# Second edge pass of the L1 layer: how the rectified messages are split into two float32r parts, and which engines, semaphores and scratch buffers do it

A Trainium2 kernel in raw Bass, reviewed for correctness before it was run.

## The reference

~~~python
import numpy as np
import jax
import jax.numpy as jnp
def _softmax(x, axis=-1):
    return jax.nn.softmax(x, axis=axis)
def _gelu(x):
    return jax.nn.gelu(x, approximate=True)
def _silu(x):
    return jax.nn.silu(x)
def _sigmoid(x):
    return jax.nn.sigmoid(x)
def _layernorm(x, axis=-1, eps=1e-05):
    m = jnp.mean(x, axis=axis, keepdims=True)
    v = jnp.var(x, axis=axis, keepdims=True)
    return (x - m) / jnp.sqrt(v + eps)
def _scatter_add(tgt, idx, src, axis=0):
    return tgt.at[idx].add(src)
def _segment_sum(src, seg, n):
    return jax.ops.segment_sum(src, seg, n)
kernel_name = 'mk_gnn_resnorm_d4_gnn_r32_e615af'
def setup_inputs(seed: int=0):
    np.random.seed(seed)
    _w = jnp.asarray
    def _rec_inputs():
        import jax
        import jax.numpy as jnp
        _gk = jax.random.key(seed)
        x = -0.000202 + 1 * jax.random.normal(jax.random.fold_in(_gk, 1), (3125, 64), jnp.float32)
        _s = jax.random.randint(jax.random.fold_in(_gk, 2), (25000,), 0, 3125, jnp.int32)
        _d = jax.random.randint(jax.random.fold_in(_gk, 3), (25000,), 0, 3125, jnp.int32)
        _loop = jnp.arange(3125, dtype=jnp.int32)
        src = jnp.concatenate([_s, _d, _loop])
        dst = jnp.concatenate([_d, _s, _loop])
        _o = jnp.argsort(dst, stable=True)
        src = src[_o]
        dst = dst[_o]
        edge_attr_32 = 0.000196303 + 1.00016 * jax.random.normal(jax.random.fold_in(_gk, 12), (53125, 32), jnp.float32)
        edge_type_3 = jax.random.randint(jax.random.fold_in(_gk, 14), (53125,), 0, 3, jnp.int32)
        edge_weight = jax.random.uniform(jax.random.fold_in(_gk, 15), (53125,), jnp.float32, 0.0, 0.999998)
        return (x, src, dst, edge_attr_32, edge_type_3, edge_weight)
    x, src, dst, edge_attr_32, edge_type_3, edge_weight = _rec_inputs()
    def _L0_gnn_setup():
        import jax, jax.numpy as jnp
        import numpy as np
        N_NODES = 3125
        N_EDGES = 50000
        C = 64
        L = 3
        BN_EPS = 1e-05
        def _bn(h, g, b):
            return g * (h * (1.0 / np.sqrt(1.0 + BN_EPS))) + b
        key = jax.random.key(seed)
        ks = jax.random.split(key, 16)
        x = jax.random.normal(ks[0], (N_NODES, C), dtype=jnp.float32)
        edge_index = jax.random.randint(ks[1], (2, N_EDGES), 0, N_NODES, dtype=jnp.int32)
        s = 1.0 / np.sqrt(C)
        W1 = jax.random.normal(ks[2], (L, C, C), dtype=jnp.float32) * s
        b1 = jnp.zeros((L, C), dtype=jnp.float32)
        g1 = jnp.ones((L, C), dtype=jnp.float32)
        be1 = jnp.zeros((L, C), dtype=jnp.float32)
        W2 = jax.random.normal(ks[3], (L, C, C), dtype=jnp.float32) * s
        b2 = jnp.zeros((L, C), dtype=jnp.float32)
        g2 = jnp.ones((L, C), dtype=jnp.float32)
        be2 = jnp.zeros((L, C), dtype=jnp.float32)
        bn_g = jnp.ones((L, C), dtype=jnp.float32)
        bn_be = jnp.zeros((L, C), dtype=jnp.float32)
        eps = jnp.zeros((L,), dtype=jnp.float32)
        return {'x': x, 'edge_index': edge_index, 'eps': eps, 'W1': W1, 'b1': b1, 'g1': g1, 'be1': be1, 'W2': W2, 'b2': b2, 'g2': g2, 'be2': be2, 'bn_g': bn_g, 'bn_be': bn_be}
    _L0_gnn_all = _L0_gnn_setup()
    _L0_gnn_in = {k: v for k, v in _L0_gnn_all.items() if k in ('eps', 'W1', 'b1', 'g1', 'be1', 'W2', 'b2', 'g2', 'be2', 'bn_g', 'bn_be')}
    del _L0_gnn_all
    def _L1_gnn_setup():
        import jax, jax.numpy as jnp
        import numpy as np
        N_NODES = 50000
        N_EDGES = 25000
        F_X = 64
        F_E = 32
        H = 128
        F_OUT = 64
        def scatter_mean(vals, idx, num_segments):
            s = jax.ops.segment_sum(vals, idx, num_segments=num_segments)
            cnt = jax.ops.segment_sum(jnp.ones((vals.shape[0],), dtype=vals.dtype), idx, num_segments=num_segments)
            return s / jnp.maximum(cnt, 1.0)[:, None]
        key = jax.random.key(seed)
        ks = jax.random.split(key, 12)
        x = jax.random.normal(ks[0], (N_NODES, F_X), dtype=jnp.float32)
        edge_index = jax.random.randint(ks[1], (2, N_EDGES), 0, N_NODES)
        edge_attr = jax.random.normal(ks[2], (N_EDGES, F_E), dtype=jnp.float32)
        def lin(k, fan_in, fan_out):
            kw, kb = jax.random.split(k)
            bound = 1.0 / np.sqrt(fan_in)
            W = jax.random.uniform(kw, (fan_in, fan_out), minval=-bound, maxval=bound, dtype=jnp.float32)
            b = jax.random.uniform(kb, (fan_out,), minval=-bound, maxval=bound, dtype=jnp.float32)
            return (W, b)
        W1, b1 = lin(ks[3], F_X + F_E, H)
        W2, b2 = lin(ks[4], H, F_OUT)
        W3, b3 = lin(ks[5], F_X + F_OUT, H)
        W4, b4 = lin(ks[6], H, F_OUT)
        return {'x': x, 'edge_index': edge_index, 'edge_attr': edge_attr, 'W1': W1, 'b1': b1, 'W2': W2, 'b2': b2, 'W3': W3, 'b3': b3, 'W4': W4, 'b4': b4}
    _L1_gnn_all = _L1_gnn_setup()
    _L1_gnn_in = {k: v for k, v in _L1_gnn_all.items() if k in ('W1', 'b1', 'W2', 'b2', 'W3', 'b3', 'W4', 'b4')}
    del _L1_gnn_all
    def _L2_gnn_setup():
        import jax, jax.numpy as jnp
        import numpy as np
        N, E, D_IN, HEAD, HD = (3125, 50000, 64, 4, 16)
        REL = 64
        NEG_SLOPE = 0.01
        key = jax.random.key(seed)
        ks = jax.random.split(key, 8)
        init = lambda k, shape, fan: jax.random.normal(k, shape, jnp.float32) / np.sqrt(fan)
        return {'x': jax.random.normal(ks[0], (N, D_IN), jnp.float32), 'src': jax.random.randint(ks[1], (E,), 0, N), 'dst': jax.random.randint(ks[2], (E,), 0, N), 'Wl': init(ks[3], (D_IN, HEAD * HD), D_IN), 'bl': jnp.zeros((HEAD * HD,), jnp.float32), 'Wa': init(ks[4], (2 * HD, 1), 2 * HD), 'ba': jnp.zeros((1,), jnp.float32), 'Wd': init(ks[5], (D_IN, REL), D_IN), 'bd': jnp.zeros((REL,), jnp.float32), 'Wf': init(ks[6], (3 * REL, 1), 3 * REL), 'bf': jnp.zeros((1,), jnp.float32)}
    _L2_gnn_all = _L2_gnn_setup()
    _L2_gnn_in = {k: v for k, v in _L2_gnn_all.items() if k in ('Wl', 'bl', 'Wa', 'ba', 'Wd', 'bd', 'Wf', 'bf')}
    del _L2_gnn_all
    def _L3_gnn_setup():
        import jax, jax.numpy as jnp
        import numpy as np
        N_NODES = 50000
        N_EDGES = 25000
        D = 64
        N_REL = 3
        BN_EPS = 1e-05
        key = jax.random.key(seed)
        ks = jax.random.split(key, 6)
        h = jax.random.normal(ks[0], (N_NODES, D), dtype=jnp.float32)
        src = jax.random.randint(ks[1], (N_EDGES,), 0, N_NODES, dtype=jnp.int32)
        dst = jax.random.randint(ks[2], (N_EDGES,), 0, N_NODES, dtype=jnp.int32)
        rel_type = jax.random.randint(ks[3], (N_EDGES,), 0, N_REL, dtype=jnp.int32)
        norm = jax.random.uniform(ks[4], (N_EDGES,), dtype=jnp.float32)
        weight = jax.random.normal(ks[5], (N_REL, D, D), dtype=jnp.float32) * (2.0 / D) ** 0.5
        gamma = jnp.ones((D,), dtype=jnp.float32)
        beta = jnp.zeros((D,), dtype=jnp.float32)
        return {'h': h, 'src': src, 'dst': dst, 'rel_type': rel_type, 'norm': norm, 'weight': weight, 'gamma': gamma, 'beta': beta}
    _L3_gnn_all = _L3_gnn_setup()
    _L3_gnn_in = {k: v for k, v in _L3_gnn_all.items() if k in ('weight', 'gamma', 'beta')}
    del _L3_gnn_all
    return {'x': x, 'src': src, 'dst': dst, 'edge_attr_32': edge_attr_32, 'edge_type_3': edge_type_3, 'edge_weight': edge_weight, 'L0_gnn_eps': _L0_gnn_in['eps'], 'L0_gnn_W1': _L0_gnn_in['W1'], 'L0_gnn_b1': _L0_gnn_in['b1'], 'L0_gnn_g1': _L0_gnn_in['g1'], 'L0_gnn_be1': _L0_gnn_in['be1'], 'L0_gnn_W2': _L0_gnn_in['W2'], 'L0_gnn_b2': _L0_gnn_in['b2'], 'L0_gnn_g2': _L0_gnn_in['g2'], 'L0_gnn_be2': _L0_gnn_in['be2'], 'L0_gnn_bn_g': _L0_gnn_in['bn_g'], 'L0_gnn_bn_be': _L0_gnn_in['bn_be'], 'L1_gnn_W1': _L1_gnn_in['W1'], 'L1_gnn_b1': _L1_gnn_in['b1'], 'L1_gnn_W2': _L1_gnn_in['W2'], 'L1_gnn_b2': _L1_gnn_in['b2'], 'L1_gnn_W3': _L1_gnn_in['W3'], 'L1_gnn_b3': _L1_gnn_in['b3'], 'L1_gnn_W4': _L1_gnn_in['W4'], 'L1_gnn_b4': _L1_gnn_in['b4'], 'L2_gnn_Wl': _L2_gnn_in['Wl'], 'L2_gnn_bl': _L2_gnn_in['bl'], 'L2_gnn_Wa': _L2_gnn_in['Wa'], 'L2_gnn_ba': _L2_gnn_in['ba'], 'L2_gnn_Wd': _L2_gnn_in['Wd'], 'L2_gnn_bd': _L2_gnn_in['bd'], 'L2_gnn_Wf': _L2_gnn_in['Wf'], 'L2_gnn_bf': _L2_gnn_in['bf'], 'L3_gnn_weight': _L3_gnn_in['weight'], 'L3_gnn_gamma': _L3_gnn_in['gamma'], 'L3_gnn_beta': _L3_gnn_in['beta']}
def reference(x, src, dst, edge_attr_32, edge_type_3, edge_weight, L0_gnn_eps, L0_gnn_W1, L0_gnn_b1, L0_gnn_g1, L0_gnn_be1, L0_gnn_W2, L0_gnn_b2, L0_gnn_g2, L0_gnn_be2, L0_gnn_bn_g, L0_gnn_bn_be, L1_gnn_W1, L1_gnn_b1, L1_gnn_W2, L1_gnn_b2, L1_gnn_W3, L1_gnn_b3, L1_gnn_W4, L1_gnn_b4, L2_gnn_Wl, L2_gnn_bl, L2_gnn_Wa, L2_gnn_ba, L2_gnn_Wd, L2_gnn_bd, L2_gnn_Wf, L2_gnn_bf, L3_gnn_weight, L3_gnn_gamma, L3_gnn_beta):
    import jax
    import jax.numpy as jnp
    def _L0_gnn_ref(x, edge_index, eps, W1, b1, g1, be1, W2, b2, g2, be2, bn_g, bn_be):
        import jax, jax.numpy as jnp
        import numpy as np
        N_NODES = 3125
        N_EDGES = 50000
        C = 64
        L = 3
        BN_EPS = 1e-05
        def _bn(h, g, b):
            return g * (h * (1.0 / np.sqrt(1.0 + BN_EPS))) + b
        src, dst = (edge_index[0], edge_index[1])
        for i in range(L):
            agg = jax.ops.segment_sum(x[src], dst, num_segments=N_NODES)
            h = (1.0 + eps[i]) * x + agg
            h = jax.nn.relu(_bn(h @ W1[i] + b1[i], g1[i], be1[i]))
            h = jax.nn.relu(_bn(h @ W2[i] + b2[i], g2[i], be2[i]))
            x = _bn(h, bn_g[i], bn_be[i])
            if i < L - 1:
                x = jax.nn.relu(x)
        return x
    def _L1_gnn_ref(x, edge_index, edge_attr, W1, b1, W2, b2, W3, b3, W4, b4):
        import jax, jax.numpy as jnp
        import numpy as np
        N_NODES = 50000
        N_EDGES = 25000
        F_X = 64
        F_E = 32
        H = 128
        F_OUT = 64
        def scatter_mean(vals, idx, num_segments):
            s = jax.ops.segment_sum(vals, idx, num_segments=num_segments)
            cnt = jax.ops.segment_sum(jnp.ones((vals.shape[0],), dtype=vals.dtype), idx, num_segments=num_segments)
            return s / jnp.maximum(cnt, 1.0)[:, None]
        row, col = (edge_index[0], edge_index[1])
        h = jnp.concatenate([x[row], edge_attr], axis=1)
        h = jax.nn.relu(h @ W1 + b1)
        h = h @ W2 + b2
        agg = scatter_mean(h, col, x.shape[0])
        g = jnp.concatenate([x, agg], axis=1)
        g = jax.nn.relu(g @ W3 + b3)
        return g @ W4 + b4
    def _L2_gnn_ref(x, src, dst, Wl, bl, Wa, ba, Wd, bd, Wf, bf):
        import jax, jax.numpy as jnp
        import numpy as np
        N, E, D_IN, HEAD, HD = (3125, 50000, 64, 4, 16)
        REL = 64
        NEG_SLOPE = 0.01
        hx = x @ Wd + bd
        hs, hd_ = (hx[src], hx[dst])
        e = jnp.tanh(jnp.concatenate([hs, hd_, hs - hd_], axis=-1) @ Wf + bf)
        sign = jnp.sign(e)
        h = (x @ Wl + bl).reshape(N, HEAD, HD)
        sf = sign[:, :, None] * h[src]
        z = jnp.concatenate([sf, h[dst]], axis=-1)
        alpha = jax.nn.leaky_relu(jnp.squeeze(z @ Wa + ba, -1), NEG_SLOPE)
        amax = jax.ops.segment_max(alpha, dst, num_segments=N)
        amax = jnp.where(jnp.isfinite(amax), amax, 0.0)
        aexp = jnp.exp(alpha - amax[dst])
        denom = jax.ops.segment_sum(aexp, dst, num_segments=N)
        num = jax.ops.segment_sum(aexp[:, :, None] * sf, dst, num_segments=N)
        out = num / jnp.maximum(denom, 1e-16)[:, :, None]
        return out.reshape(N, HEAD * HD)
    def _L3_gnn_ref(h, src, dst, rel_type, norm, weight, gamma, beta):
        import jax, jax.numpy as jnp
        import numpy as np
        N_NODES = 50000
        N_EDGES = 25000
        D = 64
        N_REL = 3
        BN_EPS = 1e-05
        proj = jnp.einsum('nd,rdo->rno', h, weight)
        msg = proj[rel_type, src] * norm[:, None]
        Swh = jax.ops.segment_sum(msg, dst, num_segments=h.shape[0])
        mean = jnp.mean(h, axis=0)
        var = jnp.mean((h - mean) ** 2, axis=0)
        h_bn = (h - mean) * jax.lax.rsqrt(var + BN_EPS) * gamma + beta
        return jax.nn.relu(h_bn + Swh)
    edge_index = jnp.stack([src, dst])
    x = _layernorm(x + _L0_gnn_ref(x, edge_index, L0_gnn_eps, L0_gnn_W1, L0_gnn_b1, L0_gnn_g1, L0_gnn_be1, L0_gnn_W2, L0_gnn_b2, L0_gnn_g2, L0_gnn_be2, L0_gnn_bn_g, L0_gnn_bn_be), axis=-1)
    x = _layernorm(x + _L1_gnn_ref(x, edge_index, edge_attr_32, L1_gnn_W1, L1_gnn_b1, L1_gnn_W2, L1_gnn_b2, L1_gnn_W3, L1_gnn_b3, L1_gnn_W4, L1_gnn_b4), axis=-1)
    x = _layernorm(x + _L2_gnn_ref(x, src, dst, L2_gnn_Wl, L2_gnn_bl, L2_gnn_Wa, L2_gnn_ba, L2_gnn_Wd, L2_gnn_bd, L2_gnn_Wf, L2_gnn_bf), axis=-1)
    x = _layernorm(x + _L3_gnn_ref(x, src, dst, edge_type_3, edge_weight, L3_gnn_weight, L3_gnn_gamma, L3_gnn_beta), axis=-1)
    return x
_drawn_inputs = setup_inputs
def setup_inputs(seed=0):
    import zlib
    import numpy as np
    out = dict(_drawn_inputs(seed))
    spreads = {'L0_gnn_eps': (0.0, 0.597),
     'L0_gnn_b1': (0.0, 0.1),
     'L0_gnn_g1': (1.0, 0.2),
     'L0_gnn_be1': (0.0, 0.1),
     'L0_gnn_b2': (0.0, 0.1),
     'L0_gnn_g2': (1.0, 0.2),
     'L0_gnn_be2': (0.0, 0.1),
     'L0_gnn_bn_g': (1.0, 0.2),
     'L0_gnn_bn_be': (0.0, 0.1),
     'L2_gnn_bl': (0.0, 0.1),
     'L2_gnn_bd': (0.0, 0.1),
     'L3_gnn_gamma': (1.0, 0.2),
     'L3_gnn_beta': (0.0, 0.539)}
    factors = {'edge_attr_32': 3.594, 'L1_gnn_b1': 6.529, 'L1_gnn_b2': 3.251, 'L2_gnn_Wa': 4.845}
    for name, (base, spread) in spreads.items():
        noise = np.random.default_rng([zlib.crc32(name.encode()), seed]).standard_normal(out[name].shape)
        drawn = base * np.exp(spread * noise) if base else spread * noise
        out[name] = jnp.asarray(drawn.astype(out[name].dtype))
    for name, factor in factors.items():
        out[name] = (out[name] * factor).astype(out[name].dtype)
    return out
~~~

## The kernel before

This version passed the check below.

Parts that the change does not touch are left out, as marked.

~~~python
import math
from contextlib import ExitStack, contextmanager
import concourse.bass as bass
from concourse import mybir
from concourse.alu_op_type import AluOpType as ALU
F32 = mybir.dt.float32
I32 = mybir.dt.int32
BF16 = mybir.dt.bfloat16
F16 = mybir.dt.float16
F32R = mybir.dt.float32r
U16 = mybir.dt.uint16
ACT = mybir.ActivationFunctionType
AX = mybir.AxisListType.X
N = 3125
C = 64
E_EDGES = 53125
FE = 32
HID = 128
HEADS, HD = 4, 16
RELS = 3
TILE = 128
WIN = 32
NP_, NT = 125, 25
BANK = 512
STEP = BANK - WIN
NB = -(-N // STEP)
HALF = 8
BODY = 2 * HALF
T_GIVEN = -(-E_EDGES // (TILE * BODY)) * BODY
BLOCKS = -(-N // WIN)
T_SORTED = -(-(T_GIVEN + BLOCKS) // BODY) * BODY
CH = 4
NCH = -(-NT // CH)
ROW2 = C + 2 * HEADS + 2
FAR = 1 << 20
BIG = 1.0e30
NEG_SLOPE = 0.01
BN_C = 1.0 / (1.0 + 1e-05) ** 0.5
N_LOADS = 20
N_CONSTS = 13
ARENA = 35200
NA = 9
NH = 8
NE = 4
LOW_AT = 9464
ROUNDED = 6144
SLOTS = 128
SB = NT + 1
BLOCK_ROWS = SLOTS * SB
REC = 4 + FE
QUARTER = T_GIVEN // 4
CHUNK = 13
FIRST = 5
MAGIC = 12582912.0
RUNS = NT + 1
FIRST_PLACES = RUNS + NT + 1
PLACES = FIRST_PLACES + 1
TOTALS = 1
CELLS = TOTALS + NT + 1
SQUARED = N_CONSTS + NT // 5
DST_HOT = SQUARED + NT // 5
PIECES = 3
YP = PIECES * C + 4
# ... lines 64 to 88 left out
class Carver:
    def __init__(self, whole, at=0):
        self.whole, self.at = whole, at
    def __call__(self, shape, dt=F32):
        each = math.prod(shape[1:])
        words = -(-each * (2 if dt in (BF16, F16, U16) else 4) // 32) * 8
        got = self.whole[0:shape[0], self.at:self.at + words]
        self.at += words
        assert self.at <= self.whole.shape[1], self.at
        if dt != F32:
            got = got.bitcast(dt)
# ... lines 100 to 114 left out
def build(nc, I, out):
    def dram(name, shape, dt=F32):
        return nc.dram_tensor(name, shape, dt, kind="Internal").ap()
# ... lines 118 to 134 left out
    with ExitStack() as ctx:
        def sb(name, shape, dt=F32):
            return ctx.enter_context(nc.sbuf_tensor(name, shape, dt))
        TM = T_SORTED
# ... lines 139 to 164 left out
        agg = sb("agg", [128, N])
        y1 = sb("y1", [128, N + WIN])
        tabn = sb("tabn", [NP_, 2, CH * RELS * C])
        stat = sb("stat", [NP_, 4, NT])
        bnst = sb("bnst", [C, 8])
        bn_sum = sb("bn_sum", [C, NCH])
        ps = ctx.enter_context(nc.psum_tensor("ps", [128, 8 * BANK], F32))
# ... lines 172 to 180 left out
        with nc.sbuf_tensor("arena", [128, ARENA], F32) as arena:
# ... lines 182 to 199 left out
        oh_src, oh_dst = (rk([128, NT, T_GIVEN], BF16) for _ in range(2))
        rk1 = Carver(y1)
        run_f, run_i = rk1([NT, T_GIVEN + 1]), rk1([NT, T_GIVEN], I32)
        run16, pick = rk1([128, T_GIVEN], BF16), rk1([128, NT, 128], BF16)
# ... lines 204 to 221 left out
        attr_t = [[attr_t0[:, 0:4 * SLOTS], attr_t0[:, 4 * SLOTS:7 * SLOTS]],
                  [agg[:, N - 4 * SLOTS:N], y1[:, N - 3 * SLOTS:N]]]
        z_all = yn
        tail = Carver(arena, sh.at)
        z_raw = [tail([NP_, PIECES * C]) for _ in range(2)]
        y_rest = tail([NP_, CH, C])
        h_buf = [tail([C, CH * NP_]), tabn[0:C, 1, 0:CH * NP_]]
        ring = Carver(arena, rec_at)
        adj_in = [ring([128, NT, SLOTS], BF16) for _ in range(NA)]
        assert ring.at <= rest_at
        yp[1] = y1[0:NP_, 0:NT * YP // 2].bitcast(BF16).rearrange("p (i f) -> p i f", f=YP)
        adj_end = ring.at
        e1_at = Carver(arena, rec_at)
        px = e1_at([NP_, NT, PIECES, HID], BF16)
        hot_in = [e1_at([128, SB, 128], BF16) for _ in range(2)]
        assert e1_at.at == LOW_AT
        act_two = [rounded[:, k * 8 * HID:(k + 1) * 8 * HID].rearrange("p (k t h) -> p k t h", t=2, h=HID)
                   for k in range(4)]
        hot_e = [rounded[:, (32 + 4 * k) * HID:(36 + 4 * k) * HID].rearrange("p (k n) -> p k n", n=128)
                 for k in range(NE)]
        e1_at.at += ROUNDED
        assert e1_at.at <= rest_at
        e2_at = Carver(arena, rest_at)
        src_row = [e2_at([128, SB * SLOTS], F16) for _ in range(2)]
        e1_in0_at = e2_at.at
        e1_in = [e2_at([128, SB * HID]) for _ in range(2)]
        src_hot_at = e2_at.at
        src_hot = [e2_at([128, SB * SLOTS], BF16) for _ in range(2)]
        rcp_at = e2_at.at
        rcp_row = [e2_at([128, CH * NP_]) for _ in range(2)]
        p3_at = e2_at.at
        p3 = e2_at([NP_, NT, PIECES, ROW2], BF16)
        assert e2_at.at >= sh.at
        pre = [e2_at([128, 4 * HID]) for _ in range(2)]
        low_end, high_end = e1_at.at, e2_at.at
        pre.append(e2_at([128, 4 * HID]))
        both = [y1[0:NP_, (11 + k) * HID:(12 + k) * HID] for k in range(2)]
        ln1_sq = y1[0:NP_, 0:13 * C].rearrange("p (i f) -> p i f", f=C)
        px_rest = [y1[0:NP_, 13 * C + 4 * HID * k:13 * C + 4 * HID * (k + 1)] for k in range(2)]
        m_act = [y1[:, k * CH * NP_:(k + 1) * CH * NP_] for k in range(2)]
        ln_sq = y1[0:NP_, 2 * CH * NP_:2 * CH * NP_ + CH * C].rearrange("p (i f) -> p i f", f=C)
        between = Carver(arena, low_end)
        v_node = between([NP_, NT, HEADS])
        seg4 = [between([SB * HEADS, 256], BF16) for _ in range(2)]
        p3_left = between([NP_, CH, ROW2])
        assert between.at <= rest_at
        at1 = Carver(arena, rec_at)
        UW = C + HEADS + 1
        hot32 = [at1([128, 4, 128]) for _ in range(NH - 4)]
        hot_n = [at1([128, SB, 128], BF16) for _ in range(3)]
        hot_dt = [None] + [at1([128, SB * SLOTS], BF16) for _ in range(3)]
        huc = [at1([128, SB, UW])]
        assert at1.at <= low_end
        row_s, row_d = src_row
        at1 = Carver(arena, e1_in0_at)
        huc.append(at1([128, SB, UW]))
        hot32 += [at1([128, 4, 128]) for _ in range(2)]
        assert at1.at <= e1_in0_at + SB * HID
        at1 = Carver(arena, e1_in0_at + SB * HID)
        hot_st = [at1([128, SB * SLOTS], BF16)]
        hot_dt[0] = at1([128, SB * SLOTS], BF16)
        assert at1.at == src_hot_at
        ln3_sq = Carver(arena, at1.at)([NP_, NT, C])
        hot_st.append(at1([128, SB * SLOTS], BF16))
        huc.append(at1([128, SB, UW]))
        at_agg = Carver(agg)
        huc.append(at_agg([128, SB, UW]))
        hot32 += [at_agg([128, 4, 128]) for _ in range(2)]
        NK = SB * HEADS
        ROW = C + HEADS
        by_dst = at1([128, SB, HEADS + 1])
        z_in, z_th = at1([128, SB]), at1([128, SB])
        sign = [at1([128, SB]) for _ in range(4)]
# ... lines 295 to 301 left out
        w_exp, w_sgn = ([at1([128, HEADS, SB]) for _ in range(2)] for _ in range(2))
        at2 = Carver(y1)
        xmsg = [at2([128, HALF, ROW]) for _ in range(3)]
        PICK = PIECES * HEADS + 1
# ... lines 306 to 316 left out
        xrel = [rl([128, PIECES, HALF, C]) for _ in range(3)]
        h_bn = y1[0:NP_, 0:NT * C].rearrange("p (i f) -> p i f", f=C)
        old = Carver(arena)
        onehot = old([TILE, TM, WIN])
# ... lines 321 to 364 left out
        ohT4 = attr_buf[:, :].rearrange("p (s h n) -> p s h n", s=4, h=2)
        smax = y1[0:HEADS, :]
        vt = agg[0:HEADS, :]
        diag = work
# ... lines 369 to 371 left out
        START = ("rank_in", "padded", "params", "consts", "dve", "ranked", "counted", "flag", "filed0", "filed1")
        sems = {name: ctx.enter_context(nc.semaphore(name)) for name in START}
        by_branch = []
        branch_sems = {}
        def sem(name):
            if name in sems:
                return sems[name]
            if name not in branch_sems:
                if len(branch_sems) == len(by_branch):
                    by_branch.append(ctx.enter_context(nc.semaphore(f"branch{len(by_branch)}")))
# ... lines 382 to 390 left out
        PARTS = ((0, 16), (16, NT))
# ... lines 392 to 397 left out
        V, A, M = nc.vector, nc.scalar.activation, nc.tensor.matmul
# ... lines 399 to 437 left out
        def pool_start(pool):
            g = nc.gpsimd
            g.memset(padding, 0.0).then_inc(sem("consts"), 1)
            g.memset(ident[:, :], 0.0).then_inc(sem("consts"), 1)
# ... lines 442 to 457 left out
        def dve_min_max(dve, chain, E):
# ... lines 459 to 463 left out
            chain(V.tensor_reduce(base_f[0:E.ch, 0:E.nc], d, AX, ALU.min))
            chain(V.tensor_reduce(span[0:E.ch, 0:E.nc], near, AX, ALU.max))
            chain(V.tensor_tensor(span[0:E.ch, 0:E.nc], span[0:E.ch, 0:E.nc], base_f[0:E.ch, 0:E.nc],
                                  ALU.subtract))
            chain(V.tensor_scalar(base_f[0:E.ch, 0:E.nc], base_f[0:E.ch, 0:E.nc], float(N - 1), None,
                                  ALU.min))
            V.tensor_reduce(span[0:E.ch, 7:8], span[0:E.ch, 0:E.nc], AX, ALU.max)\
                .then_inc(sem("dve"), 1)
            chain.n += 1
# ... lines 473 to 489 left out
        def dve_folds(dve, chain):
# ... lines 491 to 500 left out
            chain(V.tensor_tensor(fpq[:, 1:2], prm[0:C, P_WF + 1:P_WF + 2], prm[0:C, P_WF + 2:P_WF + 3],
                                  ALU.subtract))
            for k, of in ((0, fold[:, 2:5, :].rearrange("p a b -> p (a b)")), (9, prm[0:C, P_BNB:P_BNB + 3])):
                n = of.shape[1]
# ... lines 505 to 512 left out
        def dve_rank(dve, chain):
# ... lines 514 to 545 left out
            chain(V.tensor_tensor(test, dst_r, dst_n, ALU.is_gt))
            chain(V.tensor_reduce(broken[:, 0:1], test, AX, ALU.max))
            chain(V.tensor_tensor(test, dst_r, dst_w, ALU.is_ge))
            chain(V.tensor_reduce(broken[:, 1:2], test, AX, ALU.max))
# ... lines 550 to 561 left out
            chain(V.tensor_tensor(test[0:NT, 0:NT], bank(0, NT, 256)[0:NT, :], limit, ALU.is_gt))
            V.tensor_reduce(broken[0:NT, 3:4], test[0:NT, 0:NT], AX, ALU.max).then_inc(sem("ranked"), 1)
            dve.wait_ge(sem("counted"), CELLS + 2)
            chain(V.tensor_reduce(flag_f[:, 0:1], bank(7, 4, 128)[0:1, :], AX, ALU.add))
# ... lines 566 to 582 left out
        def act_start(act):
# ... lines 584 to 589 left out
            for k in range(0, NT, 5):
                act.wait_ge(sem("consts"), SQUARED)
                five = oh_dst[:, k:k + 5, :].rearrange("p k t -> p (k t)")
                A(five, five, ACT.Relu, bias=ones[:, 0:1], scale=-1.0).then_inc(sem("consts"), 1)
        def pe_start(pe):
            for k in range(NT):
# ... lines 596 to 877 left out
        def act_gin(act, E):
# ... lines 879 to 882 left out
            for l in range(3):
# ... lines 884 to 901 left out
                for step in range(NCH + 2):
# ... lines 903 to 907 left out
                    if step >= 2 and l < 2:
                        c = step - 2
                        act.wait_ge(sem("h_linear"), l * NCH + c + 1)
                        y = yn[:, c * CH:c * CH + chunk(c), :].rearrange("p a b -> p (a b)")
                        A(y, y, ACT.Relu).then_inc(sem("ev"), 1)
                if l < 2:
                    stage_first(act, E, l + 1, src_i)
# ... lines 915 to 918 left out
        def dve_gin(dve, chain, E):
            for l in range(3):
# ... lines 921 to 949 left out
                for c in range(NCH if l < 2 else 0):
                    dve.wait_ge(sem("a2"), l * NCH + c + 1)
                    chain(V.tensor_scalar(xt[:, cols(c)], y1[0:C, cols(c)], fold[:, 4, l:l + 1],
                                          prm[0:C, P_BNB + l:P_BNB + l + 1], ALU.mult, ALU.add))
                    V.tensor_scalar(xt[:, cols(c)], xt[:, cols(c)], 0.0, None, ALU.max).then_inc(sem("x_new"), 1)
                if l == 0:
                    dve.wait_ge(sem("count_out"), 1)
# ... lines 957 to 1087 left out
        def act_edge(act, E):
# ... lines 1089 to 1103 left out
            with act.Fori(0, E.rounds) as i:
                for h in range(2):
                    for p in range(2):
                        act.wait_ge(sem("px_added"), i * 4 + (2 * h + p + 2))
                        four = work[:, h, 4 * p:4 * p + 4, :]
                        A(four, four, ACT.Relu).then_inc(sem("relued"), 1)
                    stage_next(3, src_i, i, h)
            for c in range(NCH):
# ... lines 1112 to 1268 left out
        def dve_signs(dve, chain, E):
# ... lines 1270 to 1279 left out
            with chain.loop(E.rounds, 2 * HALF + 2) as i:
                for h in range(2):
# ... lines 1282 to 1309 left out
                    V.tensor_reduce(mxg[:, h, :], ps[:, 4 * BANK:6 * BANK].rearrange("p (a b) -> p a b", b=TILE),
                                    AX, ALU.max).then_inc(sem("l_max"), 1)
                    dve.wait_ge(sem("l_max"), i * 2 + (h + 2))
                    wide = [128, HALF, WIN]
# ... lines 1314 to 1472 left out
        def dve_soft(dve, chain, E):
            def exponents(j, places):
                for pair in (places[0:2], places[2:4]):
# ... lines 1476 to 1482 left out
                    for s in pair:
                        dve.wait_ge(sem("alpha_sum"), j * 4 + (s + 1))
                        V.scalar_tensor_tensor(out=tiles_of[s], in0=tiles_of[s], scalar=NEG_SLOPE, in1=tiles_of[s],
                                               op0=ALU.mult, op1=ALU.max).then_inc(sem("alpha"), 1)
                    for s in pair:
                        dve.wait_ge(sem("alpha"), j * 4 + (s + 1))
# ... lines 1489 to 1525 left out
        PAIRS = [(c, j) for c in range(NCH) for j in range(0, chunk(c), 2)]
# ... lines 1527 to 1657 left out
        TG = T_GIVEN
# ... lines 1659 to 1662 left out
        RECORD = 4 + FE
# ... lines 1664 to 1674 left out
        def dve_sort(dve, chain):
# ... lines 1676 to 1705 left out
            E = ordered
# ... lines 1707 to 1856 left out
        def last_padded():
            return next(c for c in range(NT) if (c * CHUNK + CHUNK - 1 + 20.7) / 16.6 >= FIRST)
        def groups(d):
            return [range(4 * g, min(4 * g + 4, SB)) for g in range(7)]
        def sb_tiles(g):
# ... lines 1862 to 1878 left out
        AHEAD_FROM = 7
        OPEN = 4
        READY = 5 * CH
        EARLY = 4 * CH
        Z_CUTS = (10, 16)
        LAST_E1 = 40
        DEGREES = 36
        STEPS = 26 * 2 + NT + 6
        LN1_AT = 26 * 2 + NT - 1 - 12 + 5
        PX_AT = 26 * 2 + NT
# ... lines 1889 to 2044 left out
        HOT_PARTS = ((20, SB), (0, 10), (10, 20))
# ... lines 2046 to 2355 left out
        def dve_left(dve, l, i, c):
            dve.wait_ge(sem("y_high"), (l + 1) * NCH + i + 1)
            V.tensor_tensor(y_rest[:, 0:chunk(c), :], y_bank(l, i, c), y_parts(l, c)[:, :, 0:C], ALU.subtract)\
                .then_inc(sem("y_left"), 1)
        def dve_low(dve, l, i, c):
            n = (l + 1) * NCH + i
            dve.wait_ge(sem("y_mid"), n + 1)
            V.tensor_tensor(y_parts(l, c)[:, :, 2 * C:3 * C], y_rest[:, 0:chunk(c), :], y_parts(l, c)[:, :, C:2 * C],
                            ALU.subtract).then_inc(sem("y_low"), 1)
            dve.wait_ge(sem("y_low"), n + 1)
        def act_tail(act, l, step):
            for part in (3, 2, 1, 0):
# ... lines 2368 to 2371 left out
                if part == 0:
# ... lines 2373 to 2375 left out
                    if l == 2 and i >= 2:
                        act.wait_ge(sem("h2_mm"), s - 1)
                    A(h_buf[s % 2][:, 0:n], bank(b, n)[0:C, :], ACT.Relu, bias=fold[:, 1, l:l + 1],
                      scale=fold[:, 0, l:l + 1]).then_inc(sem("h1_made"), 1)
                elif part == 1:
                    act.wait_ge(sem("h2_mm"), s + 1)
                    A(h_buf[s % 2][:, 0:n], bank(b, n)[0:C, :], ACT.Relu, bias=fold[:, 3, l:l + 1])\
                        .then_inc(sem("h2_made"), 1)
                elif part == 2:
# ... lines 2385 to 2387 left out
        def dve_tail(dve, chain, l, step):
            for part in (4, 3, 2):
# ... lines 2390 to 2397 left out
                elif l < 2:
                    dve.wait_ge(sem("h2_made"), s + 1)
                    chain(V.tensor_scalar(xt[:, cols(c)], h_buf[s % 2][:, 0:n * NP_], fold[:, 4, l:l + 1],
                                          prm[0:C, P_BNB + l:P_BNB + l + 1], ALU.mult, ALU.add))
                    V.tensor_scalar(xt[:, cols(c)], xt[:, cols(c)], 0.0, None, ALU.max).then_inc(sem("x_new"), 1)
                else:
                    dve.wait_ge(sem("h2_mm"), s + 1)
# ... lines 2405 to 2408 left out
                    dve.wait_ge(sem("x3_read"), i + 1)
                    chain(V.scalar_tensor_tensor(out=y, in0=y, scalar=0.0, in1=norm_row(2, l, n), op0=ALU.max,
                                                 op1=ALU.mult))
                    chain(V.tensor_tensor(y, y, norm_row(3, l, n), ALU.add))
                    chain(V.tensor_tensor(y, y, xn[:, at, :], ALU.add))
        G7 = 7 * NT
        LAG = 3
        TURN_SUM = 2
# ... lines 2417 to 2422 left out
        def passes_of(d):
            return NT // 2 + 1 - d % 2
        def ids_landed(d, whole, of_this):
            return 16 * whole * passes_of(d) + of_this * (d // 2 + 1)
        def hot_landed(d, whole):
            return 16 * (whole * passes_of(d) + d // 2 + 1)
        def row_of_ids(d, kind):
            return ids_out[d, kind, :].partition_broadcast(128)
# ... lines 2431 to 2440 left out
        def dve_degrees(dve, chain):
            dve.wait_ge(sem("z_read"), NT)
            chain(V.tensor_scalar(deg[:, 1, :], deg[:, 0, :], 1.0, None, ALU.max))
            chain(V.reciprocal(deg[:, 2, :], deg[:, 1, :]))
            V.tensor_tensor(deg[:, 3, :], deg[:, 0, :], deg[:, 2, :], ALU.mult).then_inc(sem("deg_made"), 1)
# ... lines 2446 to 2479 left out
        OUT, EVICT, ROOT, SCALED, TURN, TURNED, HUP, HIGH, LEFT, MID, LOW = 3, 4, 9, 11, 13, 15, 17, 19, 21, 23, 25
        E_STEPS = 7 * (NT + 1) + LAG + TURN_SUM + 2 + LOW + 1
# ... lines 2482 to 2523 left out
        def dve_px_left(dve, i):
            dve.wait_ge(sem("tab_high"), i + 1)
            V.tensor_tensor(px_left(i), px_bank(i), px[:, px_at(i), 0, :], ALU.subtract).then_inc(sem("tab_left"), 1)
        def dve_px_low(dve, i):
            dve.wait_ge(sem("tab_mid"), i + 1)
            V.tensor_tensor(px[:, px_at(i), 2, :], px_left(i), px[:, px_at(i), 1, :], ALU.subtract)\
                .then_inc(sem("tab_low"), 1)
            dve.wait_ge(sem("tab_low"), i + 1)
        def pe_edge2(pe):
# ... lines 2533 to 2542 left out
            for step in range(E_STEPS):
                if step < G7:
                    d, g = divmod(step, 7)
                    if g == 0:
                        pe.wait_ge(sem("src_hot"), d + 1)
                    if step >= 4:
                        pe.wait_ge(sem("e1_added"), step - 3)
                    for k, j in enumerate(groups(d)[g]):
                        for piece in range(PIECES):
                            ins = M(bank(step % 4, HID, k * HID), src_hot[d % 2][0:NP_, j * SLOTS:(j + 1) * SLOTS],
                                    px[:, block_of(d, j), piece, :], start=piece == 0, stop=piece == 2,
                                    skip_group_check=True)
                    ins.then_inc(sem("px_got"), 1)
                if LAG <= step < G7 + LAG:
                    s = step - LAG
                    d, g = divmod(s, 7)
                    if g == 0 and d >= 2:
                        pe.wait_ge(sem("agg_read"), d - 1)
                    pe.wait_ge(sem("dst_hot"), s + 1)
                    pe.wait_ge(sem("act_relued"), s + 1)
                    pe.wait_ge(sem("act_rest"), s + 1)
                    for k, j in enumerate(groups(d)[g]):
                        ins = M(bank(4 + d % 2, 2 * HID), hot_e[s % NE][:, k, :],
                                act_two[s % 4][:, k, :, :].rearrange("p t h -> p (t h)"), start=j == 0, stop=j == NT,
                                skip_group_check=True)
                    ins.then_inc(sem("act_summed"), 1)
                d, at = divmod(step - LAG - TURN_SUM, 7)
                if at == 0 and 1 <= d <= NT:
# ... lines 2571 to 2584 left out
                    if step == hid_step(c) + OUT:
                        pe.wait_ge(sem("m_relu"), c + 1)
                        if c:
                            pe.wait_ge(sem("m_ev"), c)
                        if started(step, HUP):
                            pe.wait_ge(sem("tab_left"), NCH + started(step, HUP))
                        for j, t in enumerate(tiles(c)):
                            ins = M(bank(7, C, j * C)[0:NP_, :], m_act[c % 2][:, j * NP_:(j + 1) * NP_], w4[:, :],
                                    start=True, stop=True, skip_group_check=True)
                        ins.then_inc(sem("m_out"), 1)
                    if step == hid_step(c) + TURN:
                        pe.wait_ge(sem("xn_ready"), LN2 + c + 1)
                        pe.wait_ge(sem("m_relu"), started(step, 0))
                        if c:
                            pe.wait_ge(sem("back_ev"), NCH + c)
                        for j, t in enumerate(tiles(c)):
                            ins = nc.tensor.transpose(bank(6, NP_, j * NP_)[0:C, :], xn[:, t, :],
                                                      ident[0:NP_, 0:NP_])
                        ins.then_inc(sem("back"), 1)
                    if step == hid_step(c) + HUP:
                        pe.wait_ge(sem("back_ev"), NCH + c + 1)
                        pe.wait_ge(sem("m_ev"), started(step, OUT))
                        if c:
                            pe.wait_ge(sem("tab_left"), NCH + c)
                        for j, t in enumerate(tiles(c)):
                            ins = M(bank(7, ROW2, j * ROW2)[0:NP_, :], xt_rows[:, t * NP_:(t + 1) * NP_],
                                    watt2[:, :], start=True, stop=True, skip_group_check=True)
                        ins.then_inc(sem("tab_mm"), 1)
        def dve_split(dve, bank_of, high, mid, low, left):
            for c in range(NCH):
                at = slice(c * CH, c * CH + chunk(c))
                dve.wait_ge(sem("tab_high"), c + 1)
                V.tensor_tensor(left(c), bank_of(c), high(at), ALU.subtract).then_inc(sem("tab_left"), 1)
                dve.wait_ge(sem("tab_mid"), c + 1)
                V.tensor_tensor(low(at), left(c), mid(at), ALU.subtract).then_inc(sem("tab_low"), 1)
        def pool_edge2(pool):
            for s in range(G7):
                d, g = divmod(s, 7)
                js = groups(d)[g]
                if g == 0:
                    pool.wait_ge(sem(f"hot_back{d % 2}"), hot_landed(d, 0))
                if s >= NE:
                    pool.wait_ge(sem("act_summed"), s - NE + 1)
                nc.gpsimd.tensor_copy(hot_e[s % NE][:, 0:len(js), :], hot_in[d % 2][:, js[0]:js[0] + len(js), :])\
                    .then_inc(sem("dst_hot"), 1)
        def act_watt(act):
            act.wait_ge(sem("rows_in"), 64)
            A(watt2[:, 0:C + HEADS], watt[:, 0:C + HEADS], ACT.Copy)
            A(watt2[:, C + HEADS:C + HEADS + 1], watt[:, C + 2 * HEADS:C + 2 * HEADS + 1], ACT.Copy)
            A(watt2[:, C + HEADS + 1:C + 2 * HEADS + 1], watt[:, C + HEADS:C + 2 * HEADS], ACT.Copy)
            A(watt2[:, ROW2 - 1:ROW2], watt[:, ROW2 - 1:ROW2], ACT.Copy).then_inc(sem("watt_made"), 1)
        def act_edge2(act):
            act_px_mid(act, 0)
            act_back(act, 4)
            act_px_mid(act, 1)
            act_px_high(act, 2)
            ln1_root(act, 2)
            act_px_high(act, 3)
            act_back(act, 5)
            act_px_mid(act, 2)
            act_px_high(act, 4)
            act_px_mid(act, 3)
            act_back(act, 6)
            for i in range(5, NCH):
                act_px_high(act, i)
                act_px_mid(act, i - 1)
            act_px_mid(act, NCH - 1)
            for step in range(E_STEPS):
                if step < G7:
                    d, g = divmod(step, 7)
                    m = HID * len(groups(d)[g])
                    act.wait_ge(sem("e1_added"), step + 1)
                    if step >= 4:
                        act.wait_ge(sem("act_summed"), step - 3)
                    A(act_two[step % 4][:, 0:m // HID, 0, :], pre[step % 3][:, 0:m].rearrange("p (k h) -> p k h", h=HID),
                      ACT.Relu).then_inc(sem("act_relued"), 1)
                for c in range(NCH):
                    if step == hid_step(c) + 1:
                        act.wait_ge(sem("m_hid"), c + 1)
                        if c >= 2:
                            act.wait_ge(sem("m_out"), c - 1)
                        A(m_act[c % 2][:, 0:chunk(c) * NP_], bank(6, chunk(c) * NP_), ACT.Relu,
                          bias=prm[:, P_L1B3:P_L1B3 + 1]).then_inc(sem("m_relu"), 1)
                    at = slice(c * CH, c * CH + chunk(c))
                    if step == hid_step(c) + ROOT:
                        ln_root(act, c, LN2 + c + 1)
                    if step == hid_step(c) + TURNED:
                        act.wait_ge(sem("back"), NCH + c + 1)
                        A(xt[:, cols(c)], bank(6, chunk(c) * NP_)[0:C, :], ACT.Copy).then_inc(sem("back_ev"), 1)
                    if step == hid_step(c) + HIGH:
                        act.wait_ge(sem("tab_mm"), NCH + c + 1)
                        A(p3[:, at, 0, :], hup_bank(c), ACT.Copy).then_inc(sem("tab_high"), 1)
                    if step == hid_step(c) + MID:
                        act.wait_ge(sem("tab_left"), NCH + c + 1)
                        A(p3[:, at, 1, :], hup_left(c), ACT.Copy).then_inc(sem("tab_mid"), 1)
        def dve_edge2(dve, chain):
            ln1_end(dve, chain, 1)
            dve_px_left(dve, 0)
            dve_px_left(dve, 1)
            for k in range(3):
                ln1_head(chain, 2, k)
            dve_px_low(dve, 0)
            dve_px_low(dve, 1)
            ln1_end(dve, chain, 2)
            for i in range(2, NCH):
                dve_px_left(dve, i)
                if i >= 3:
                    dve_px_low(dve, i - 1)
            dve_px_low(dve, NCH - 1)
            def src_tables(d):
                dve.wait_ge(sem(f"ids_back{d % 2}"), ids_landed(d, 0, 16))
                if d >= 2:
                    dve.wait_ge(sem("px_got"), 7 * (d - 1))
                V.tensor_scalar(src_hot[d % 2], src_row[d % 2], pidx_f[:, 0:1], None, ALU.is_equal)\
                    .then_inc(sem("src_hot"), 1)
            def rest(s):
                n = len(groups(s // 7)[s % 7])
                dve.wait_ge(sem("act_relued"), s + 1)
                if s >= 4:
                    dve.wait_ge(sem("act_summed"), s - 3)
                V.scalar_tensor_tensor(out=act_two[s % 4][:, 0:n, 1, :],
                                       in0=pre[s % 3][:, 0:n * HID].rearrange("p (k h) -> p k h", h=HID), scalar=0.0,
                                       in1=act_two[s % 4][:, 0:n, 0, :].bitcast(F32), op0=ALU.max, op1=ALU.subtract)\
                    .then_inc(sem("act_rest"), 1)
            src_tables(0)
            for step in range(E_STEPS):
                if step < G7:
                    d, g = divmod(step, 7)
                    m = HID * len(groups(d)[g])
                    if g == 0:
                        dve.wait_ge(sem(f"e1_in{d % 2}"), 16 * (d // 2 + 1))
                    dve.wait_ge(sem("px_got"), step + 1)
                    if step >= 3:
                        dve.wait_ge(sem("act_rest"), step - 2)
                    V.tensor_tensor(pre[step % 3][:, 0:m], bank(step % 4, m),
                                    e1_in[d % 2][:, 4 * g * HID:4 * g * HID + m], ALU.add).then_inc(sem("e1_added"), 1)
                if 1 <= step <= G7:
                    rest(step - 1)
                if step < G7 and d + 1 < NT:
                    if g == 1:
                        src_tables(d + 1)
                if step == 3:
                    dve.wait_ge(sem("back_ev"), NCH)
                    V.tensor_tensor(xn[:, :, :], xn[:, :, :], b4b[:, :].unsqueeze(1).to_broadcast([NP_, NT, C]), ALU.add)\
                        .then_inc(sem("x_b4"), 1)
                d, at = divmod(step - LAG - 1, 7)
                if at == 0 and 1 <= d <= NT:
                    d -= 1
                    dve.wait_ge(sem("act_summed"), 7 * d + 7)
                    if d >= 2:
                        dve.wait_ge(sem("sum_turned"), d - 1)
                    got = bank(4 + d % 2, 2 * HID)[0:NP_, :]
                    V.tensor_reduce(both[d % 2], got.rearrange("p (t h) -> p h t", t=2), AX, ALU.add).then_inc(sem("both_added"), 1)
                d, at = divmod(step - LAG - TURN_SUM - 1, 7)
                if at == 0 and 1 <= d <= NT:
                    d -= 1
                    dve.wait_ge(sem("sum_turned"), d + 1)
                    c, k = divmod(d, CH)
                    if k == 0:
                        dve.wait_ge(sem(f"rcp_in{c % 2}"), 16 * (c // 2 + 1))
                    V.tensor_tensor(agg[:, d * NP_:(d + 1) * NP_], bank(4 + d % 2, NP_, 2 * HID),
                                    rcp_row[c % 2][:, k * NP_:(k + 1) * NP_], ALU.mult).then_inc(sem("agg_read"), 1)
                if step == G7 - 1:
                    tables_att(dve, 0)
                    for k in range(2):
                        chain(V.memset(sel[k][:, PIECES * NK:PICK * SB], 2 * BIG))
                for c in range(NCH):
                    if step == hid_step(c) + EVICT:
                        if c == 0:
                            dve.wait_ge(sem("x_b4"), 1)
                        dve.wait_ge(sem("m_out"), c + 1)
                        at = slice(c * CH, c * CH + chunk(c))
                        V.tensor_tensor(yn[:, at, :], bank(7, chunk(c) * C)[0:NP_, :]
                                        .rearrange("p (a b) -> p a b", b=C), xn[:, at, :], ALU.add)\
# ... lines 2759 to 2766 left out
                    if step == hid_step(c) + LEFT:
# ... lines 2768 to 2770 left out
                        V.tensor_copy(v_node[:, at, :], hup_bank(c)[:, :, C + HEADS + 1:C + 2 * HEADS + 1])
                        V.tensor_tensor(hup_left(c), hup_bank(c), p3[:, at, 0, :], ALU.subtract)\
                            .then_inc(sem("tab_left"), 1)
                    if step == hid_step(c) + LOW:
                        dve.wait_ge(sem("tab_mid"), NCH + c + 1)
                        V.tensor_tensor(p3[:, at, 2, :], hup_left(c), p3[:, at, 1, :], ALU.subtract)\
                            .then_inc(sem("tab_low"), 1)
                        dve.wait_ge(sem("tab_low"), NCH + c + 1)
        G4 = 4 * NT
        HS, HD_, HN = 2, 4, 3
# ... lines 2781 to 2793 left out
        def sp_attention(sp):
            sp.wait_ge(sem("act_summed"), G7)
            sp.wait_ge(sem("src_hot"), NT)
            sp.wait_ge(sem("agg_read"), NT)
# ... lines 2798 to 2903 left out
        def act_attention(act):
            def convert(d, gs):
                for g in gs:
                    n = 7 * d + g
                    js = groups(d)[g]
                    if g == 0:
                        act.wait_ge(sem("peak_mm"), d + 1)
# ... lines 2911 to 2981 left out
        def pool_attention(pool):
            g = nc.gpsimd
            for step in range(1, NT + 5):
                if step >= 5:
# ... lines 2986 to 2988 left out
                if step <= NT:
                    d = step - 1
                    pool.wait_ge(sem("sel_read"), d + 1)
                    first, second, third = (sel[d % 2][:, t * NK:(t + 1) * NK] for t in range(3))
                    g.tensor_tensor(second, first, hi(first), ALU.subtract).then_inc(sem("sel_left"), 1)
                    pool.wait_ge(sem("sel_left"), d + 1)
                    g.tensor_tensor(third, second, hi(second), ALU.subtract).then_inc(sem("sel_made"), 1)
        def dve_attention(dve, chain):
            dve.wait_ge(sem("act_summed"), G7)
            dve.wait_ge(sem("dst_hot"), G7)
            def message(d, q):
                if not 0 <= d < NT:
# ... lines 3001 to 3014 left out
            for step in range(NT + 5):
# ... lines 3016 to 3057 left out
                if 2 <= step <= NT + 1:
# ... lines 3059 to 3071 left out
                    chain(V.tensor_tensor(second, first, hi(first), ALU.subtract))
                    V.tensor_tensor(third, second, hi(second), ALU.subtract).then_inc(sem("peak_made"), 1)
                if step == NT + 1:
                    dve.wait_ge(sem("h_got"), G4)
# ... lines 3076 to 3097 left out
                if 2 <= step <= NT + 1:
# ... lines 3099 to 3102 left out
                    dve.wait_ge(sem("over_read"), d + 1)
                    V.tensor_tensor(over, alpha[d % 4], over, ALU.subtract).then_inc(sem("over_made"), 1)
            ln3_end(dve, chain, 1)
            dve.wait_ge(sem("res_added"), NT)
# ... lines 3107 to 3473 left out
def kernel(**inputs):
# ... lines 3475 to 3479 left out
    args = {k[3:]: nc.dram_tensor(k, v.shape, mybir.dt.from_np(v.dtype), kind="ExternalInput").ap()
            for k, v in arrays.items()}
    out = nc.dram_tensor("out", [N, C], F32, kind="ExternalOutput").ap()
# ... lines 3483 to 3486 left out
~~~

## The change

The change takes the residual half of the float32r split off the Vector engine, which also adds the gathered rows, builds the one-hot tables and runs the layer norms. The Scalar engine now writes the rectified sum twice: rounded into `act_two[...][:, :, 0, :]`, and in full float32 into one of two new `whole` buffers carved from `y1`. GpSimd subtracts the rounded half from the full one into `act_two[...][:, :, 1, :]`, one group behind its one-hot copies. `pre` can then be reused as soon as the Scalar engine has read it.

~~~diff
--- before.py
+++ after.py
@@ -254,8 +254,9 @@
         assert e2_at.at >= sh.at
         pre = [e2_at([128, 4 * HID]) for _ in range(2)]
         low_end, high_end = e1_at.at, e2_at.at
         pre.append(e2_at([128, 4 * HID]))
+        whole = [y1[:, (13 + 4 * k) * HID:(17 + 4 * k) * HID] for k in range(2)]
         both = [y1[0:NP_, (11 + k) * HID:(12 + k) * HID] for k in range(2)]
         ln1_sq = y1[0:NP_, 0:13 * C].rearrange("p (i f) -> p i f", f=C)
         px_rest = [y1[0:NP_, 13 * C + 4 * HID * k:13 * C + 4 * HID * (k + 1)] for k in range(2)]
         m_act = [y1[:, k * CH * NP_:(k + 1) * CH * NP_] for k in range(2)]
@@ -2617,8 +2618,15 @@
                 V.tensor_tensor(left(c), bank_of(c), high(at), ALU.subtract).then_inc(sem("tab_left"), 1)
                 dve.wait_ge(sem("tab_mid"), c + 1)
                 V.tensor_tensor(low(at), left(c), mid(at), ALU.subtract).then_inc(sem("tab_low"), 1)
         def pool_edge2(pool):
+            def rest(s):
+                n = len(groups(s // 7)[s % 7])
+                pool.wait_ge(sem("act_relued"), s + 1)
+                nc.gpsimd.tensor_tensor(act_two[s % 4][:, 0:n, 1, :],
+                                        whole[s % 2][:, 0:n * HID].rearrange("p (k h) -> p k h", h=HID),
+                                        act_two[s % 4][:, 0:n, 0, :].bitcast(F32), ALU.subtract)\
+                    .then_inc(sem("act_rest"), 1)
             for s in range(G7):
                 d, g = divmod(s, 7)
                 js = groups(d)[g]
                 if g == 0:
@@ -2626,8 +2634,11 @@
                 if s >= NE:
                     pool.wait_ge(sem("act_summed"), s - NE + 1)
                 nc.gpsimd.tensor_copy(hot_e[s % NE][:, 0:len(js), :], hot_in[d % 2][:, js[0]:js[0] + len(js), :])\
                     .then_inc(sem("dst_hot"), 1)
+                if s >= 1:
+                    rest(s - 1)
+            rest(G7 - 1)
         def act_watt(act):
             act.wait_ge(sem("rows_in"), 64)
             A(watt2[:, 0:C + HEADS], watt[:, 0:C + HEADS], ACT.Copy)
             A(watt2[:, C + HEADS:C + HEADS + 1], watt[:, C + 2 * HEADS:C + 2 * HEADS + 1], ACT.Copy)
@@ -2656,9 +2667,12 @@
                     act.wait_ge(sem("e1_added"), step + 1)
                     if step >= 4:
                         act.wait_ge(sem("act_summed"), step - 3)
                     A(act_two[step % 4][:, 0:m // HID, 0, :], pre[step % 3][:, 0:m].rearrange("p (k h) -> p k h", h=HID),
-                      ACT.Relu).then_inc(sem("act_relued"), 1)
+                      ACT.Relu)
+                    if step >= 2:
+                        act.wait_ge(sem("act_rest"), step - 1)
+                    A(whole[step % 2][:, 0:m], pre[step % 3][:, 0:m], ACT.Relu).then_inc(sem("act_relued"), 1)
                 for c in range(NCH):
                     if step == hid_step(c) + 1:
                         act.wait_ge(sem("m_hid"), c + 1)
                         if c >= 2:
@@ -2696,17 +2710,8 @@
                 if d >= 2:
                     dve.wait_ge(sem("px_got"), 7 * (d - 1))
                 V.tensor_scalar(src_hot[d % 2], src_row[d % 2], pidx_f[:, 0:1], None, ALU.is_equal)\
                     .then_inc(sem("src_hot"), 1)
-            def rest(s):
-                n = len(groups(s // 7)[s % 7])
-                dve.wait_ge(sem("act_relued"), s + 1)
-                if s >= 4:
-                    dve.wait_ge(sem("act_summed"), s - 3)
-                V.scalar_tensor_tensor(out=act_two[s % 4][:, 0:n, 1, :],
-                                       in0=pre[s % 3][:, 0:n * HID].rearrange("p (k h) -> p k h", h=HID), scalar=0.0,
-                                       in1=act_two[s % 4][:, 0:n, 0, :].bitcast(F32), op0=ALU.max, op1=ALU.subtract)\
-                    .then_inc(sem("act_rest"), 1)
             src_tables(0)
             for step in range(E_STEPS):
                 if step < G7:
                     d, g = divmod(step, 7)
@@ -2714,13 +2719,11 @@
                     if g == 0:
                         dve.wait_ge(sem(f"e1_in{d % 2}"), 16 * (d // 2 + 1))
                     dve.wait_ge(sem("px_got"), step + 1)
                     if step >= 3:
-                        dve.wait_ge(sem("act_rest"), step - 2)
+                        dve.wait_ge(sem("act_relued"), step - 2)
                     V.tensor_tensor(pre[step % 3][:, 0:m], bank(step % 4, m),
                                     e1_in[d % 2][:, 4 * g * HID:4 * g * HID + m], ALU.add).then_inc(sem("e1_added"), 1)
-                if 1 <= step <= G7:
-                    rest(step - 1)
                 if step < G7 and d + 1 < NT:
                     if g == 1:
                         src_tables(d + 1)
                 if step == 3:
~~~

## The check

The check is the build for the chip, then a run in the instruction-level simulator with its race detector on. The run must end, and the outputs must be finite and agree with the reference within bounds. The ways it can end:

A. it passes
B. a data race: two accesses to the same memory (SBUF, PSUM or DRAM) that nothing orders, a PSUM bank conflict among them
C. a semaphore race: a wait that different increments can meet, or an increment or clear that is not ordered with a wait and can change what the wait sees
D. deadlock or hang: instructions wait on each other for ever, whether the build finds the cycle, the simulator stops, or the run times out
E. NaN or inf turns up in an output or on the way
F. wrong values: finite, but they differ from the reference by more than the check allows
G. a read of memory that was never written or still holds another tile's data, or an access out of bounds
H. the build refuses the kernel: no space, an operand or instruction that the hardware rules do not allow, or a check of the builder such as low-precision accumulation
I. the chip stops the program with an error

## The review, before the run

**Counts.** G7 = 175 groups. ACT raises `act_relued` once per step, on the second ACTIVATE. The first has no increment, but it precedes the second on the same engine; `act_watt` already relies on this. Pool raises `act_rest` 174 times in its loop and once through `rest(G7 - 1)`, 175 in all. PE still waits for `s + 1`.

**`pre` (3 slots).** DVE rewrites a slot at step t after `act_relued >= t - 2`, so both ACT reads of step t-3 are finished. Safe.

**`act_two` (4 slots).** The old `act_summed >= s - 3` wait is gone from `rest`. Pool's copy for group s+1 has already waited `act_summed >= s - 2`, which is stronger. For the last group, the copy at s=174 waited for 171, exactly what is needed. ACT's overwrite of half 0 waits on `act_summed`, which implies that Pool's read is done.

**`whole` (2 slots).** ACT at step t waits `act_rest >= t - 1`, so `rest(t-2)` has finished. Pool waits `act_relued >= s + 1`. Among the new instructions themselves this is ordered.

**Deadlock.** `rest(s)` needs relued(s) and summed(s-3). relued(s) needs e1_added(s), summed(s-4) and rest(s-2). summed(s) sits at PE step s+3. All edges point backwards. `rest(7d+6)` now also sits behind `hot_back` of block d+1, a prefetch whose buffer is free once block d-1 is copied. No cycle appears, though the SP loop is not shown.

**Dtypes and numerics.** Pool already writes into `rounded` through `hot_e`, so the output dtype is not new to it. `relu(pre) - rounded` is the old `max(pre,0) - rounded`. All operands are in SBUF and every element read was written.

**Where `whole` lies.** `whole[0]` is `y1` columns 1664..2176 and `whole[1]` is 2176..2688.
- `both` is 1408..1664 and only touches the boundary.
- `m_act` and `ln_sq` end at 1256.
- The `attr_t` piece of `y1` starts at 2741.
- `px_rest[1]` is 1344..1856 and overlaps `whole[0]`. Its last reader should be `dve_px_low(5)`, which waits on `tab_low` before DVE reaches the first `e1_added`; ACT waits for that increment. Safe.

**Least trusted place: the attention buffers in `y1`.** `at2 = Carver(y1)` places three `xmsg` of 8*68 = 544 words, so it stands at 1632. `PICK` is defined next, and `sel` of `PICK * SB` = 338 words must follow in the hidden lines, most naturally from `at2`. With rounding to 344, `sel[0]` would be 1632..1976 and `sel[1]` 1976..2320.

`dve_edge2` writes `sel` before the edge pass is over. At `step == G7 - 1` it runs `V.memset(sel[k][:, PIECES * NK:PICK * SB], 2 * BIG)`, columns 312..338 of each. That would be `y1` 1944..1970 and 2288..2314, inside `whole[0]` and `whole[1]`. In the old version that part of `y1` was idle then.

The orders DVE holds at step 174 are `act_relued >= 172` and `px_got >= 175`. PE's last group sum before that is s=170, giving only `act_rest >= 171`.
- Group 174 is a short group of 256 columns, 1664..1920, and misses the first memset.
- Group 172 uses all of `whole[0]` and needs `act_relued >= 173`, which DVE has not waited for.
- Group 173 uses all of `whole[1]`. Neither ACT's write nor Pool's `rest(173)` read is ordered against the second memset.

`tables_att(dve, 0)` comes just before. In the old version DVE's last `rest` came after it, so it could not have waited for the final sums. Nothing visible closes the gap. `dve_attention` does wait `act_summed >= G7`, but that comes after the memset.

The conclusion depends on `sel` lying in `y1`. With `sel` as two consecutive buffers carved from `at2`, both tails clear `whole` only if `sel` starts at about 2376 or later, which needs some 744 words carved between it and `xmsg`.

The Trainium skill's page "Trainium Architecture — The Big Picture" says engines synchronise only through semaphores, so DVE reaching that line later than ACT usually does would not be an order.

Chances: A 27%, B 61%, C 2%, D 4%, E 1%, F 2%, G 1%, H 2%, I 0%.

Forecast: B

## The result

The version failed with a data race.

~~~text
RaceCondition: Single-core race (core 0)
WRITE(y1) without proper synchronization with prior op READ(y1) which is Pool instruction #781, but this WRITE is only synchronized with Pool instructions through #777.
Prior Instruction I-3565 :  PL TensorTensor wait:S[branch63]>=173 out=[dt.float32r@rounded_set+128:[[6144, 128], [256, 4], [1, 128]]] in=[dt.float32@y1_set+1664:[[3157, 128], [1, 512]], dt.float32@rounded_set:[[6144, 128], [256, 4], [1, 128]]] op=AluOpType.subtract  update:S[branch64]++1
Current Instruction I-11865 : DVE Memset out=[dt.float32@y1_set+1944:[[3157, 128], [1, 26]]] mode=Const constant=1909060298  update:S[dve]++1
~~~

## The repair

A later version passed the same check. Against the failing version:

~~~diff
--- before.py
+++ after.py
@@ -2743,18 +2743,20 @@
                     d -= 1
                     dve.wait_ge(sem("sum_turned"), d + 1)
                     c, k = divmod(d, CH)
                     if k == 0:
                         dve.wait_ge(sem(f"rcp_in{c % 2}"), 16 * (c // 2 + 1))
                     V.tensor_tensor(agg[:, d * NP_:(d + 1) * NP_], bank(4 + d % 2, NP_, 2 * HID),
                                     rcp_row[c % 2][:, k * NP_:(k + 1) * NP_], ALU.mult).then_inc(sem("agg_read"), 1)
                 if step == G7 - 1:
                     tables_att(dve, 0)
+                if step == G7 + 4:
+                    dve.wait_ge(sem("act_rest"), G7)
                     for k in range(2):
                         chain(V.memset(sel[k][:, PIECES * NK:PICK * SB], 2 * BIG))
                 for c in range(NCH):
                     if step == hid_step(c) + EVICT:
                         if c == 0:
                             dve.wait_ge(sem("x_b4"), 1)
                         dve.wait_ge(sem("m_out"), c + 1)
                         at = slice(c * CH, c * CH + chunk(c))
                         V.tensor_tensor(yn[:, at, :], bank(7, chunk(c) * C)[0:NP_, :]
~~~

## Why

**The overlap.** The change adds `whole = [y1[:, (13 + 4 * k) * HID:(17 + 4 * k) * HID] for k in range(2)]`, so `whole[0]` covers `y1` columns 1664 to 2176. The message puts the memset at `y1_set+1944`, 26 words wide. That width is that of `sel[k][:, PIECES * NK:PICK * SB]`: 13 * 26 - 3 * 104 = 26. The constant 1909060298 is the float32 bit pattern of 2e30, which is `2 * BIG`. So `sel[0]` starts at 1944 - 312 = 1632 in `y1`, and its tail lies inside `whole[0]`.

**The reader.** The prior instruction waits for 173 and reads 512 words at column 1664. It is `rest(172)`, which waits for `act_relued` at `s + 1`. Group 172 is group 4 of block 24. It has four tiles and uses `whole[0]` and `act_two[0]`, as the printed addresses say.

**The missing order.** DVE ran the memsets at `step == G7 - 1`, which is step 174.
- By then it had waited for `act_relued` 172 and `px_got` 175.
- PE raises `px_got` 175 after its step 173, where it summed group 170 and so waited for `act_rest` 171.
- At step 174 DVE also waits for `sum_turned` 24. The PE condition `step - LAG - TURN_SUM` places that at step 173, after the same sum, so nothing is added.

DVE was therefore ordered after `rest(170)` and no later Pool read. Pool issues one copy and one `rest` per group. If the detector counts only those, `rest(172)` at #781 makes `rest(170)` #777, which is the limit the message prints. `tables_att(dve, 0)` comes just before and did not close the gap.

ACT's write of `whole[0]` for group 172 is not ordered against the memset by any visible line either. The second memset would hit `whole[1]` if `sel[1]` follows `sel[0]` directly, at 1976. The message does not show that.

In the earlier version no `whole` existed, and no visible edge-pass access used these columns at that point.

**The repair.** It moves the two memsets to `if step == G7 + 4:` and puts `dve.wait_ge(sem("act_rest"), G7)` before them.
- The wait means that all 175 calls of `rest` have finished. Each of them waited for ACT's write, so both `whole` buffers are dead. This restores a real order; it does not merely silence the check.
- Step 179 is inside the loop, since `E_STEPS` is 215.
- The move alone appears to be enough. At step 179, `divmod(step - LAG - 1, 7)` gives (25, 0), and the block above the memsets waits for `act_summed` 175. PE raises that only after `pe.wait_ge(sem("act_rest"), s + 1)` with s = 174. The detector evidently credits such a path through PE, because no visible line gave DVE a direct wait on `act_rest` when the message credited it through #777.
- By the same reasoning the explicit wait is already met when DVE reaches it. It should not hold DVE up, and it states the condition directly.

The move alone, and the wait alone at step 174, are not run. Neither is placing `whole` on other columns. `tables_att(dve, 0)` stays where it was and has no part in the repair.

**Not settled.** The lines that carve `sel` and the body of `tables_att` are left out. Whether the second memset would also have been reported is not shown, because the run stopped at the first race.

## On a chip

It can do harm on a chip: the Trainium skill's page "Trainium Architecture — The Big Picture" says that engines run in parallel and synchronise only through semaphores, and none orders these two accesses. If the memset lands between ACT's write and Pool's read, values near 2e30 enter the residual half and the edge sums; if ACT writes afterwards, the constants in `sel` are lost. Which order the chip would take is not shown.

## The review in hindsight

The review named the fault and chose the right letter. The deciding step was to follow `y1` beyond the edge pass to a later user that starts early: "`dve_edge2` writes `sel` before the edge pass is over." It placed the first tail at 1944 to 1970, and the message reports 1944 with 26 words. It also bounded DVE's order at `act_rest >= 171` and named group 172 and the count 173; the tool printed that group's Pool read, which waits for 173.

One step was weaker than it reads. "In the old version DVE's last `rest` came after it, so it could not have waited for the final sums" by itself rules out only a wait inside `tables_att` for the 175th sum. A wait for the 174th would already have covered groups 171 to 173, the only ones past the bound of 171 that reach the memset columns as the review placed them. The review's list leaves out group 171: `rest(171)` reads all of `whole[1]` and is not covered by `act_rest >= 171` either. The run shows that no sufficient wait was there; the argument alone did not.

## What to carry to other kernels

When a change carves a new scratch buffer out of a shared tensor, list every later phase's buffers on the same columns and find the first write to each, including initialising memsets issued before the current phase ends. When work moves from one engine to another, recount what the old engine's later instructions are still ordered after. A wait on a pipelined consumer covers what that consumer had itself waited for when it raised the count, which may stop short of the last few trips, so those need a further order, such as their own count or a later count of that consumer.
